# A change to a kernel

A Trainium2 kernel in raw Bass. Each change is traced through the code before it is run; then its result is given, and at the end why.

## The inputs

The reference program's inputs, by name, type and shape:

~~~text
x: float32 [3125, 256]
src: int32 [53125]
dst: int32 [53125]
edge_type_2: int32 [53125]
edge_weight: float32 [53125]
L0_gnn_W_rel: float32 [2, 256, 256]
L0_gnn_b_rel: float32 [2, 256]
L0_gnn_W_ih: float32 [1024, 256]
L0_gnn_b_ih: float32 [1024]
L0_gnn_b_hh: float32 [1024]
L0_gnn_W1: float32 [128, 256]
L0_gnn_b1: float32 [128]
L0_gnn_W2: float32 [128, 128]
L0_gnn_b2: float32 [128]
L0_gnn_W3: float32 [256, 128]
L0_gnn_b3: float32 [256]
L1_gnn_W1: float32 [256, 256]
L1_gnn_b1: float32 [256]
L1_gnn_W2: float32 [256, 256]
L1_gnn_b2: float32 [256]
L1_gnn_eps: float32 [1]
L1_gnn_offset: float32 [256]
L1_gnn_scale: float32 [256]
~~~

## The kernel

This version passes the check below. Parts that the changes do not touch are left out, as marked.

~~~python
from contextlib import ExitStack
import concourse.bass as bass
from concourse import mybir
P = 128
F32 = mybir.dt.float32
I32 = mybir.dt.int32
ALU = mybir.AluOpType
ACT = mybir.ActivationFunctionType
AX = mybir.AxisListType
GROUP = 8
ACCS = 4
LAG = 3
def gnn_kernel(nc, x, src, dst, edge_type_2, edge_weight, W_rel, b_rel, W_ih, b_ih, b_hh, W1, b1, W2, b2,
               W3, b3, G_W1, G_b1, G_W2, G_b2, G_eps, G_offset, G_scale, out):
    NODES, D = x.shape
    EDGES = src.shape[0]
    NT = -(-NODES // P)
    LAST = NODES - (NT - 1) * P
    ET = -(-EDGES // P)
    NG = ET // GROUP
    NPAIR = NG // 2
    ROWS = NT * P + P
    KD = D // P
    assert D == 256 and NG * GROUP == ET and NG % 2 == 0 and ET <= 512 and NPAIR == NT + 1
    assert ROWS == 26 * P and b1.shape[0] == P
    EC = -(-ET // P)
    FULL = (EC - 1) * P
    RT = ET - FULL
# ... lines 29 to 32 left out
    with ctx:
        def sb(name, shape, dt=F32):
            return ctx.enter_context(nc.sbuf_tensor(name, shape, dt))
        def sem(name):
            return ctx.enter_context(nc.semaphore(name))
        msg_table = nc.dram_tensor("msg_table", [2 * NODES + 1, D], F32).ap()
        g_table = nc.dram_tensor("g_table", [ROWS, D], F32).ap()
        acc = [nc.dram_tensor(f"acc{k}", [ROWS, D], F32).ap() for k in range(ACCS)]
        ident = sb("ident", [P, P])
# ... lines 42 to 46 left out
        ones = sb("ones", [P, P])
        minus_half = sb("minus_half", [P, 2])
        minus_one = sb("minus_one", [P, 1])
        ln_eps = sb("ln_eps", [P, 1])
        zeros = sb("zeros", [P, D])
# ... lines 52 to 58 left out
        w1T = sb("w1T", [P, KD, P])
        w2T = sb("w2T", [P, P])
        w3T = sb("w3T", [P, D])
        gw1 = sb("gw1", [P, KD, D])
        gw2 = sb("gw2", [P, KD, D])
        NB = 22
        bias_rows = sb("bias_rows", [NB, P])
        bias = sb("bias", [P, NB])
# ... lines 67 to 69 left out
        b3_row = sb("b3_row", [1, D])
        b2_row = sb("b2_row", [1, D])
        gb1_b = sb("gb1_b", [P, D])
# ... lines 73 to 76 left out
        aggT = sb("aggT", [P, KD, ROWS])
# ... lines 78 to 85 left out
        base_f = sb("base_f", [P, NG])
# ... lines 87 to 92 left out
        chk_row = sb("chk_row", [1, 4, NG])
# ... lines 94 to 101 left out
        mv = sb("mv", [P, 2, 2])
        veps = sb("veps", [P, 2])
        rstd = sb("rstd", [P, 2])
        nbias = sb("nbias", [P, 2])
        mrs = sb("mrs", [P, 2])
        hrow = sb("hrow", [P, D])
        hT = sb("hT", [P, KD, P])
# ... lines 109 to 113 left out
        oh = sb("oh", [P, 2, GROUP, P])
        tg = sb("tg", [P, 6, P])
        cell = sb("cell", [P, 2, P])
        tcell = sb("tcell", [P, 2, P])
        hn = sb("hn", [P, 2, P])
# ... lines 119 to 125 stand in the diff
        same = sb("same", [P, 2, GROUP, P])
        ohw = oh
# ... lines 128 to 132 left out
        m_sb = sb("m_sb", [P, 2, GROUP, P])
        hwin = sb("hwin", [P, 2, D])
        comb = sb("comb", [P, 2, GROUP, D])
        fa = [msgs[:, q].rearrange("p (k u) d -> p k u d", k=ACCS) for q in range(2)]
        def pair_of(buffer, slot):
            return buffer.rearrange("p a b -> p (a b)")[:, slot * 2 * D:(slot + 1) * 2 * D].rearrange("p (u d) -> p u d", u=2)
        f_s01 = pair_of(comb[:, 0], 0)
        f_s23 = [pair_of(comb[:, 0], 1 + q) for q in range(2)]
        f_tot = [pair_of(comb[:, 1], q) for q in range(2)]
# ... lines 142 to 147 stand in the diff
        s_xin = [sem(f"s_xin{i}") for i in range(3)]
        s_edges = sem("s_edges"); s_wrel = sem("s_wrel"); s_bias = sem("s_bias"); s_wts = sem("s_wts")
        s_pad = sem("s_pad"); s_zero = sem("s_zero"); s_zrow = sem("s_zrow"); s_aggz = sem("s_aggz")
# ... lines 151 to 158 left out
        s_stats = sem("s_stats"); s_aggr = sem("s_aggr"); s_veps = sem("s_veps"); s_rstd = sem("s_rstd"); s_nbias = sem("s_nbias")
        s_hrow = sem("s_hrow"); s_tr = sem("s_tr"); s_hT = sem("s_hT"); s_a = sem("s_a"); s_mid = sem("s_mid")
# ... lines 161 to 174 stand in the diff
        s_ohw = sem("s_ohw"); s_prior = sem("s_prior"); s_dup = sem("s_dup"); s_dupm = sem("s_dupm")
        s_sidx = sem("s_sidx"); s_m = sem("s_m"); s_mcopied = sem("s_mcopied"); s_comb = sem("s_comb")
        s_combsb = sem("s_combsb")
        s_hwin = [sem(f"s_hwin{b}") for b in range(2)]
        s_passed = sem("s_passed")
        s_scattered = [sem(f"s_scattered{k}") for k in range(ACCS)]
# ... lines 181 to 187 stand in the diff
        l_stored = [sem(f"l_stored{q}") for q in range(2)]
        go_aggr = sem("go_aggr"); go_scale = sem("go_scale"); go_gather = sem("go_gather")
        go_windows = sem("go_windows"); go_stage = sem("go_stage")
        block = ctx.enter_context(nc.Block())
        NPT = (NT + 1) // 2
        assert NT == 2 * NPT - 1 and NPT % 2 == 1
# ... lines 194 to 200 stand in the diff
            return e.value_load(ctrl[0:1, FLAG:FLAG + 1], min_val=0, max_val=1)
        @block.sync
        def _(sp):
# ... lines 204 to 246 left out
            sp.wait_ge(s_gidx, 1)
# ... lines 248 to 276 stand in the diff
                    clear_rows(i)
# ... lines 278 to 296 stand in the diff
                    stage_rows(i, 1)
                load_window(NPAIR - 1, 1)
                stage_rows(NPAIR - 1, 0)
                stage_rows(NPAIR - 1, 1)
            with sp.Else():
# ... lines 302 to 305 left out
                with sp.Fori(0, NG) as g:
# ... lines 307 to 316 stand in the diff
                        sp.dma_start(ix[:, 1, :], dst_i[:, bass.ds(i * (2 * GROUP) + b * GROUP, GROUP)]).then_inc(g_staged2, 16)
                        stage_rows(i, b)
            for k in range(ACCS):
                sp.wait_ge(s_scattered[k], 16 * (ET // ACCS))
            def load_sums(p, q, n):
                sp.wait_ge(l_tot, p + 1)
# ... lines 323 to 347 left out
        def _(pool):
# ... lines 349 to 394 left out
            def gather(table, index, b, signal, j0=0, j1=GROUP):
                for j in range(j0, j1):
                    pool.indirect_dma_start(msgs[:, b, j, :], None, table,
                                            bass.IndirectOffsetOnAxis(ap=ix[:, index, j:j + 1], axis=0)).then_inc(signal, 16)
            def scatter(i, b):
                pool.wait_ge(s_sstaged[b], i * 16 + 16)
                for j in range(GROUP):
# ... lines 402 to 423 stand in the diff
            flag = flag_of(pool)
            with pool.If(flag < 1):
                def gather_pair(i, v):
                    for b in range(2):
# ... lines 428 to 444 stand in the diff
                with pool.Fori(0, NG) as g:
                    pool.wait_ge(g_staged, g * 16 + 16)
                    pool.wait_ge(g_summed, g * NT)
# ... lines 448 to 457 stand in the diff
                        gather(g_table, 1, 1, g_gathered2)
                        scatter(i, b)
            pool.nop()
            def sum23(p, q, n):
                pool.wait_ge(f_loaded[q], (p - q) * (8 * ACCS) + 16 * ACCS)
                pool.wait_ge(l_tot, p + 1)
# ... lines 464 to 497 left out
        def _(act):
# ... lines 499 to 504 left out
            def norm_row(t):
                act.wait_ge(s_tr, t)
                act.wait_ge(s_nbias0, t + 1)
                act.activation(hrow[:, :], xr[:, bass.ds(t, 1), :].rearrange("p a d -> p (a d)"), ACT.Relu,
                               bias=nbias0[:, bass.ds(t, 1)], scale=rstd0[:, bass.ds(t, 1)]).then_inc(s_hrow, 1)
# ... lines 510 to 513 left out
            def mid(t, r):
                act.wait_ge(s_a, t * 2 + (r + 1))
                act.wait_ge(s_b, t * 2)
                for o in range(KD):
                    last = act.activation(midT[:, r, o, :], bank[2 + r][:, o * P:(o + 1) * P], ACT.Relu,
                                          bias=bias[:, 2 * r + o:2 * r + o + 1])
# ... lines 520 to 542 left out
            def gates(w):
                act.wait_ge(s_gates, w + 1)
                act.wait_ge(s_hn, w)
                for c in range(6):
                    half = c // 2 != 1
                    col = (0, 1, 4, 5, 6, 7)[c]
                    last = act.activation(tg[:, c, :], bank[2 + c // 4][:, (c % 4) * P:(c % 4 + 1) * P], ACT.Tanh,
                                          bias=(gate_half if half else gate_bias)[:, col:col + 1],
                                          scale=0.5 if half else 1.0)
                last.then_inc(s_tg, 1)
            def cell_tanh(w):
                act.wait_ge(s_cell, w + 1)
                act.wait_ge(s_hn, w)
                act.activation(tcell[:, :, :].rearrange("p k n -> p (k n)"), cell[:, :, :].rearrange("p k n -> p (k n)"),
                               ACT.Tanh, scale=0.5).then_inc(s_tcell, 1)
# ... lines 558 to 568 stand in the diff
                act.activation(hrow[:, :], xr[:, bass.ds(w, 1), :].rearrange("p a d -> p (a d)"), ACT.Relu,
                               bias=nbias[:, 1:2], scale=rstd[:, 1:2]).then_inc(s_hrow1, 1)
# ... lines 571 to 581 stand in the diff
                    cell_tanh(w)
                if v is not None:
                    norm_row1(v)
                if w is not None:
                    mlp1(w)
                if v is not None:
                    copy_hT1(v)
# ... lines 589 to 616 stand in the diff
                    copy_comb(i, 1)
                copy_m(NPAIR - 1, 1)
# ... lines 619 to 625 stand in the diff
                    copy_comb(i, 0)
                    copy_comb(i, 1)
            act.nop()
            def relu_turned(p, q, n):
                act.wait_ge(l_turned, p + 1)
# ... lines 631 to 658 left out
        def _(dve):
            def stats(v, n, which, applied, count, summed=None):
                dve.wait_ge(s_xin[0], 16)
                dve.wait_ge(applied, count)
                if summed is not None:
                    dve.wait_ge(s_xr, summed)
                dve.bn_stats(bst[:, which, :], v).then_inc(s_stats, 1)
# ... lines 666 to 671 stand in the diff
                dve.wait_ge(s_aggr0, t)
                dve.sem_inc(go_aggr, 1)
                dve.bn_stats(bst0[:, :], x_tile(t)).then_inc(s_stats0, 1)
                dve.wait_ge(s_stats0, t + 1)
                dve.sem_inc(go_aggr, 1)
# ... lines 677 to 693 left out
            def edge_columns():
# ... lines 695 to 701 left out
                def step(ins):
                    prep[0] += 1
                    ins.then_inc(s_prep, 1)
                    dve.wait_ge(s_prep, prep[0])
# ... lines 706 to 731 left out
                step(dve.tensor_tensor(chk_row[:, 0, 0:NG - 1], base_f[0:1, 1:NG], base_f[0:1, 0:NG - 1], ALU.is_lt))
                step(dve.tensor_reduce(chk_row[:, 1, 0:1], chk_row[:, 0, 0:NG - 1], AX.X, ALU.max))
                nw = NPAIR - LAG
# ... lines 735 to 740 stand in the diff
                dve.sem_inc(s_viol, 1)
# ... lines 742 to 745 left out
                dve.sem_inc(s_ctrl, 2)
# ... lines 747 to 787 left out
            def add_window(i, b):
                base = dve.value_load(ctrl[0:1, bass.ds(i * 2 + b, 1)], min_val=0, max_val=NODES - 1)
                dve.wait_ge(s_summed, i * 2 + (b + 3))
                dve.wait_ge(s_added, i * 2 + (b + 2))
                v = aggT[:, :, bass.ds(base, P)]
                dve.tensor_tensor(v, v, bank[b][:, 0:D].rearrange("p (k n) -> p k n", k=KD), ALU.add).then_inc(s_added, 1)
            def cell_c(w):
                dve.wait_ge(s_tg, w + 1)
                dve.wait_ge(s_tcell, w)
                dve.scalar_tensor_tensor(out=cell[:, :, :], in0=tg[:, 0:2, :], scalar=1.0, in1=tg[:, 2:4, :],
                                         op0=ALU.add, op1=ALU.mult).then_inc(s_cell, 1)
            def cell_h(w):
                dve.wait_ge(s_tcell, w + 1)
                dve.wait_ge(s_w1, w)
                dve.scalar_tensor_tensor(out=hn[:, :, :], in0=tg[:, 4:6, :], scalar=1.0, in1=tcell[:, :, :],
# ... lines 803 to 826 stand in the diff
                dve.wait_ge(s_same, i * 2 + (b + 1))
                dve.wait_ge(s_dup, i * 2 + b)
                dve.tensor_tensor(prior[:, :, :], same[:, b], earlier[:, :].unsqueeze(1).to_broadcast([P, GROUP, P]),
                                  ALU.mult).then_inc(s_prior, 1)
# ... lines 831 to 839 left out
            def weigh(i, b, what, sem_in, used):
                dve.wait_ge(sem_in, i * 2 + (b + 1))
                dve.wait_ge(*used(i, b))
                wcol = wT[:, bass.ds(i * (2 * GROUP) + b * GROUP, GROUP)].unsqueeze(2).to_broadcast([P, GROUP, P])
                dve.tensor_tensor(ohw[:, b], what, wcol, ALU.mult).then_inc(s_ohw, 1)
            dve.wait_ge(s_wT, 6)
            flag = flag_of(dve)
            with dve.If(flag < 1):
# ... lines 848 to 854 left out
                def node_round(i, w, v, more):
                    cell_c(w)
                    cell_h(w)
                    add_window(i, 0)
# ... lines 859 to 865 stand in the diff
                    residual(w)
# ... lines 867 to 893 stand in the diff
                group_round(NPAIR - 1, 1, False)
            with dve.Else():
                with dve.Fori(0, NG) as g:
                    with dve.Fori(0, NT) as w:
# ... lines 898 to 905 left out
                        dve.wait_ge(g_summed, k + 1)
                        dve.wait_ge(g_added, k)
                        v = aggT[:, :, bass.ds(w * P, P)]
                        dve.tensor_tensor(v, v, bank[0][:, 0:D].rearrange("p (k n) -> p k n", k=KD), ALU.add).then_inc(g_added, 1)
                with dve.Fori(0, NT) as w:
# ... lines 911 to 917 stand in the diff
                        sources(i, b, i * 2 + b)
                        same_source(i, b, used)
                        weigh(i, b, same[:, b], s_same, used)
                        scatter_rows(i, b)
            dve.nop()
            dve.sem_inc(l_tot, 2)
            def total(p, q, n):
                dve.wait_ge(f_loaded[q], (p - q) * (8 * ACCS) + 16 * ACCS)
# ... lines 926 to 934 stand in the diff
                for u in range(n):
# ... lines 936 to 939 left out
                dve.sem_inc(go_aggr, 1)
# ... lines 941 to 967 left out
        def _(pe):
# ... lines 969 to 1059 left out
                table_tile(t, False)
            table_tile(NT - 1, True)
# ... lines 1062 to 1078 stand in the diff
                    for k in range(KD):
                        last = pe.matmul(bank[2 + c // 4][:, (c % 4) * P:(c % 4 + 1) * P], ihT[:, c, k, :],
                                         aggT[:, k, bass.ds(w * P, P)], start=(k == 0), stop=(k == KD - 1))
                last.then_inc(s_gates, 1)
            def mlp1(w):
# ... lines 1084 to 1111 stand in the diff
                    gates(w)
                    mlp1(w)
                if v is not None:
                    turn1(v)
                    g_product(v)
# ... lines 1117 to 1184 stand in the diff
                    weights_of(i + 1, 0)
                    source_rows(i + 1, 1)
# ... lines 1187 to 1190 left out
            with pe.Else():
                with pe.Fori(0, NG) as g:
                    pe.wait_ge(g_gathered, g * (16 * GROUP) + 16 * GROUP)
                    pe.sem_inc(go_windows, 1)
# ... lines 1195 to 1201 stand in the diff
                    node_tile(None, w)
                pe.sem_inc(s_comb, 4)
                pe.wait_ge(s_grow, NT)
# ... lines 1205 to 1260 left out
~~~

## The check

Each version is built for the chip and then run in the instruction-level simulator with its race detector on. The run must end, and the outputs must be finite and agree with the reference within bounds. A version can fail by a data race, a semaphore race, a deadlock, NaN or inf, wrong values, a read of memory that it has not written, or a refusal by the build. The simulator fills memory that was never written with NaN and refuses most reads of bytes that still belong to an earlier tile. The race detector takes semaphore waits and drains, with what follows from them, as order. Queue order serves between TensorE's matmuls and transposes, except in the row-tile case below; on another engine it does not order a compute instruction's write after an earlier compute instruction's read, whatever the distance. It also counts as data races, when nothing orders them, two engines on one PSUM bank and 32-partition quadrant, reads included; two matmuls from different row tiles of one tiling mode into one bank and quadrant; and two Pool instructions in which different Q7 cores both read or both write the same 16 partitions, the cores being counted from each operand's start partition. A wait on an engine's compute instruction covers its earlier compute instructions. Most reads of SBUF or PSUM bytes last written under another tensor's name are refused, padding included.

## Change 1, to the kernel above

~~~diff
--- before.py
+++ after.py
@@ -119,7 +119,6 @@
         x1T = sb("x1T", [P, P])
         x2T = sb("x2T", [P, P])
         grow = sb("grow", [P, D])
-        gsc = sb("gsc", [P, D])
         onep = sb("onep", [P, 1])
         wloc = sb("wloc", [P, GROUP])
         scol = sb("scol", [P, 2, GROUP])
@@ -142,6 +141,7 @@
         f_rT = [pair_of(comb[:, 1], 2 + q) for q in range(2)]
         f_r = [pair_of(oh[:, 0], q) for q in range(2)]
         f_n = pair_of(oh[:, 1], 0)
+        f_own = pair_of(oh[:, 1], 1)
         f_q = [pair_of(same[:, 0], q) for q in range(2)]
         f_o = [pair_of(same[:, 1], q) for q in range(2)]
         bank = [ctx.enter_context(nc.psum_tensor(f"bank{i}", [P, 512], F32)) for i in range(8)]
@@ -161,14 +161,14 @@
         s_b = sem("s_b"); s_ysum = sem("s_ysum"); s_yrow = sem("s_yrow")
         s_ystored = [sem(f"s_ystored{r}") for r in range(2)]
         s_staged = [sem(f"s_staged{b}") for b in range(2)]
-        s_gathered = [sem(f"s_gathered{b}") for b in range(2)]
+        s_gathered = [[sem(f"s_gathered{b}{h}") for h in range(2)] for b in range(2)]
         s_oh = sem("s_oh"); s_summed = sem("s_summed"); s_added = sem("s_added")
         s_gates = sem("s_gates"); s_tg = sem("s_tg"); s_cell = sem("s_cell"); s_tcell = sem("s_tcell")
         s_hn = sem("s_hn"); s_w1 = sem("s_w1"); s_x1 = sem("s_x1"); s_w2 = sem("s_w2"); s_x2 = sem("s_x2")
         s_w3 = sem("s_w3"); s_xr = sem("s_xr"); s_hrow1 = sem("s_hrow1")
         s_tr1 = sem("s_tr1"); s_hT1 = sem("s_hT1"); s_g = sem("s_g"); s_grow = sem("s_grow"); s_gsc = sem("s_gsc")
         s_off = sem("s_off")
-        s_gstored = sem("s_gstored"); s_acc0 = sem("s_acc0")
+        s_gstored = [sem(f"s_gstored{n}") for n in range(2)]
         g_staged = sem("g_staged"); g_gathered = sem("g_gathered"); g_loc = sem("g_loc"); g_oh = sem("g_oh")
         g_summed = sem("g_summed"); g_added = sem("g_added")
         s_scol = sem("s_scol"); s_srow = sem("s_srow"); s_same = sem("s_same"); s_eq = sem("s_eq")
@@ -181,7 +181,7 @@
         s_sstaged = [sem(f"s_sstaged{b}") for b in range(2)]
         g_staged2 = sem("g_staged2"); g_gathered2 = sem("g_gathered2")
         f_loaded = [sem(f"f_loaded{q}") for q in range(2)]
-        l_s23 = sem("l_s23"); l_s01 = sem("l_s01"); l_tot = sem("l_tot"); l_turned = sem("l_turned")
+        l_s23 = sem("l_s23"); l_s01 = sem("l_s01"); l_own = sem("l_own"); l_tot = sem("l_tot"); l_turned = sem("l_turned")
         l_rT = sem("l_rT"); l_prod = sem("l_prod"); l_r = sem("l_r"); l_stats = sem("l_stats")
         l_aggr = sem("l_aggr"); l_veps = sem("l_veps"); l_rstd = sem("l_rstd"); l_mrs = sem("l_mrs")
         l_nbias = sem("l_nbias"); l_n = sem("l_n"); l_q = sem("l_q"); l_out = sem("l_out")
@@ -194,7 +194,9 @@
         X_LOADS = [(0, 3), (3, 10), (10, NT - 1)]
         LEAD = X_LOADS[0][1]
         MID = 8
-        N_CLEARED = 16 * (NT * (ACCS - 1) + ACCS + 2)
+        N_CLEARED = 16 * (NT * ACCS + ACCS + 1)
+        EARLY = NT - LAG
+        assert LAG == 3
         NSLOT = 7
         def flag_of(e):
             e.wait_ge(s_ctrl, 2)
@@ -248,29 +250,28 @@
             for b in range(2):
                 sp.dma_start(ix[:, b, :], gidx[:, b * GROUP:(b + 1) * GROUP]).then_inc(s_staged[b], 16)
             store_messages(NT - 1, LAST)
-            def store_g(w, rows):
+            def store_g(w):
                 sp.wait_ge(s_grow, w + 1)
-                sp.dma_start(g_table[bass.ds(w * P, P), :], grow[:, :]).then_inc(s_gstored, 16)
-                sp.wait_ge(s_gsc, w + 1)
-                sp.dma_start(acc[0][bass.ds(w * P, rows), :], gsc[0:rows, :]).then_inc(s_acc0, 16)
+                sp.dma_start(g_table[bass.ds(w * P, P), :], grow[:, :]).then_inc(s_gstored[w >= EARLY if isinstance(w, int) else 0], 16)
             def clear_rows(w):
-                for k in range(1, ACCS):
+                for k in range(ACCS):
                     sp.dma_start(acc[k][bass.ds(w * P, P), :], zeros[:, :]).then_inc(s_zero, 16)
             def clear_spare_rows():
                 for to in [acc[k][NT * P:ROWS, :] for k in range(ACCS)] + [g_table[NT * P:ROWS, :]]:
                     sp.dma_start(to, zeros[:, :]).then_inc(s_zero, 16)
-                sp.dma_start(acc[0][NODES:NT * P, :], zeros[0:NT * P - NODES, :]).then_inc(s_zero, 16)
-            def stage_rows(i, b):
+            def stage_rows(i, b, fresh=False):
                 sp.wait_ge(s_sidx, i * 2 + b + 1)
                 sp.sem_inc(go_stage, 1)
-                sp.wait_ge(s_passed, i * (2 * GROUP) + (b * GROUP + ACCS))
-                sp.sem_inc(go_stage, 1)
+                if not fresh:
+                    sp.wait_ge(s_passed, i * (2 * GROUP) + (b * GROUP + ACCS))
+                    sp.sem_inc(go_stage, 1)
                 sp.dma_start(sx[:, b, :], sidx[:, bass.ds(i * (2 * GROUP) + b * GROUP, GROUP)]).then_inc(s_sstaged[b], 16)
             flag = flag_of(sp)
             with sp.If(flag < 1):
                 def stage(i):
                     for b in range(2):
-                        sp.wait_ge(s_gathered[b], i * (16 * GROUP))
+                        for h in range(2):
+                            sp.wait_ge(s_gathered[b][h], i * (8 * GROUP))
                         sp.dma_start(ix[:, b, :], gidx[:, bass.ds(i * (2 * GROUP) + b * GROUP, GROUP)]).then_inc(s_staged[b], 16)
                 with sp.Fori(0, LAG + 1) as i:
                     stage(i + 1)
@@ -278,19 +279,29 @@
                 with sp.Fori(LAG + 1, NPAIR - 1) as i:
                     stage(i + 1)
                     clear_rows(i)
-                    store_g(i - (LAG + 1), P)
+                    store_g(i - (LAG + 1))
                 clear_spare_rows()
-                for w in range(NPAIR - LAG - 2, NT - 1):
-                    store_g(w, P)
-                store_g(NT - 1, LAST)
-                sp.wait_ge(s_gstored, 16 * NT)
-                sp.wait_ge(s_zero, N_CLEARED)
                 def load_window(i, b):
                     base = sp.value_load(ctrl[0:1, bass.ds(i * 2 + b, 1)], min_val=0, max_val=NODES - 1)
                     sp.wait_ge(s_comb, i * 4 + (2 * b + 2))
                     sp.dma_start(hwin[:, b, :], g_table[bass.ds(base, P), :]).then_inc(s_hwin[b], 16)
+                store_g(EARLY - 1)
+                sp.wait_ge(s_gstored[0], 16 * EARLY)
                 load_window(0, 0)
-                with sp.Fori(0, NPAIR - 1) as i:
+                load_window(0, 1)
+                sp.wait_ge(s_zero, N_CLEARED)
+                stage_rows(0, 0, fresh=True)
+                stage_rows(0, 1, fresh=True)
+                store_g(EARLY)
+                store_g(EARLY + 1)
+                load_window(1, 0)
+                stage_rows(1, 0)
+                store_g(NT - 1)
+                sp.wait_ge(s_gstored[1], 16 * (NT - EARLY))
+                load_window(1, 1)
+                load_window(2, 0)
+                stage_rows(1, 1)
+                with sp.Fori(2, NPAIR - 1) as i:
                     load_window(i, 1)
                     stage_rows(i, 0)
                     load_window(i + 1, 0)
@@ -307,10 +318,10 @@
                     sp.wait_ge(g_gathered, g * (16 * GROUP))
                     sp.dma_start(ix[:, 0, :], gidx[:, bass.ds(g * GROUP, GROUP)]).then_inc(g_staged, 16)
                 sp.wait_ge(s_zero, N_CLEARED)
-                with sp.Fori(0, NT - 1) as w:
-                    store_g(w, P)
-                store_g(NT - 1, LAST)
-                sp.wait_ge(s_gstored, 16 * NT)
+                with sp.Fori(0, EARLY) as w:
+                    store_g(w)
+                for w in range(EARLY, NT):
+                    store_g(w)
                 with sp.Fori(0, NPAIR) as i:
                     for b in range(2):
                         sp.wait_ge(g_gathered2, i * (32 * GROUP) + b * (16 * GROUP))
@@ -402,22 +413,13 @@
                     k = j % ACCS
                     if j % (GROUP // 2) == 0:
                         pool.wait_ge(s_combsb, i * 4 + (2 * b + j // (GROUP // 2) + 3))
-                    if k == 0:
-                        pool.wait_ge(s_acc0, 16 * NT)
                     pool.wait_ge(s_scattered[k], i * 64 + (32 * b + 16 * (j // ACCS)))
                     pool.sem_inc(s_passed, 1)
                     pool.indirect_dma_start(acc[k], bass.IndirectOffsetOnAxis(ap=sx[:, b, j:j + 1], axis=0),
                                             comb[:, b, j, :], None, compute_op=ALU.add).then_inc(s_scattered[k], 16)
-            def scale_bias(n, which):
-                pool.wait_ge(s_aggr, n + 1)
-                pool.sem_inc(go_scale, 1)
-                pool.tensor_scalar(veps[:, which:which + 1], mv[:, which, 1:2], 1e-5, None, ALU.add).then_inc(s_veps, 1)
+            def root(n):
                 pool.wait_ge(s_veps, n + 1)
-                pool.tensor_tensor(rstd[:, which:which + 1], veps[:, which:which + 1], minus_half[:, 0:1], ALU.pow).then_inc(s_rstd, 1)
-                pool.wait_ge(s_rstd, n + 1)
-                pool.sem_inc(go_scale, 1)
-                pool.tensor_scalar(nbias[:, which:which + 1], mv[:, which, 0:1], rstd[:, which:which + 1], -1.0,
-                                   ALU.mult, ALU.mult).then_inc(s_nbias, 1)
+                pool.tensor_tensor(rstd[:, 1:2], veps[:, 1:2], minus_half[:, 0:1], ALU.pow).then_inc(s_rstd, 1)
             for r in range(2):
                 pool.wait_ge(s_ystored[r], 16 * NT)
             pool.wait_ge(s_zrow, 16)
@@ -428,17 +430,19 @@
                         pool.wait_ge(s_staged[b], i * 16 + 16)
                         pool.wait_ge(s_summed, i * 2 + b + 1)
                         pool.sem_inc(go_gather, 1)
-                        gather(msg_table, b, b, s_gathered[b], 0, GROUP // 2)
+                        gather(msg_table, b, b, s_gathered[b][0], 0, GROUP // 2)
                         if b == 1 and v is not None:
-                            scale_bias(v, 1)
-                        gather(msg_table, b, b, s_gathered[b], GROUP // 2, GROUP)
+                            root(v)
+                        gather(msg_table, b, b, s_gathered[b][1], GROUP // 2, GROUP)
                 for i in range(LAG + 1):
                     gather_pair(i, None)
                 with pool.Fori(LAG + 1, NPAIR) as i:
                     gather_pair(i, i - (LAG + 1))
-                for w in range(NPAIR - LAG - 1, NT):
-                    scale_bias(w, 1)
-                with pool.Fori(0, NPAIR) as i:
+                for b in range(2):
+                    root(EARLY + b)
+                    scatter(0, b)
+                root(NT - 1)
+                with pool.Fori(1, NPAIR) as i:
                     scatter(i, 0)
                     scatter(i, 1)
             with pool.Else():
@@ -448,10 +452,11 @@
                     pool.sem_inc(go_gather, 1)
                     gather(msg_table, 0, 0, g_gathered)
                 with pool.Fori(0, NT) as w:
-                    scale_bias(w, 1)
+                    root(w)
                 with pool.Fori(0, NPAIR) as i:
                     for b in range(2):
-                        pool.wait_ge(s_gstored, 16 * NT)
+                        pool.wait_ge(s_gstored[0], 16 * EARLY)
+                        pool.wait_ge(s_gstored[1], 16 * (NT - EARLY))
                         pool.wait_ge(g_staged2, i * 32 + (16 * b + 16))
                         pool.wait_ge(s_comb, i * 4 + (2 * b + 4))
                         pool.sem_inc(go_gather, 1)
@@ -558,11 +563,11 @@
             def mlp1(w):
                 act.wait_ge(s_w1, w + 1)
                 act.wait_ge(s_w2, w)
-                act.activation(x1T[:, :], bank[4][:, 0:P], ACT.Relu, bias=bias[:, 20:21], scale=0.5).then_inc(s_x1, 1)
+                act.activation(x1T[:, :], bank[3][:, 2 * P:3 * P], ACT.Relu, bias=bias[:, 20:21], scale=0.5).then_inc(s_x1, 1)
             def mlp2(w):
                 act.wait_ge(s_w2, w + 1)
                 act.wait_ge(s_w3, w)
-                act.activation(x2T[:, :], bank[4][:, P:2 * P], ACT.Relu, bias=bias[:, 21:22]).then_inc(s_x2, 1)
+                act.activation(x2T[:, :], bank[3][:, 3 * P:4 * P], ACT.Relu, bias=bias[:, 21:22]).then_inc(s_x2, 1)
             def norm_row1(w):
                 act.wait_ge(s_tr1, w)
                 act.wait_ge(s_nbias, w + 1)
@@ -571,11 +576,12 @@
             def copy_hT1(w):
                 act.wait_ge(s_tr1, w + 1)
                 act.wait_ge(s_g, w)
-                act.copy(hT[:, :, :].rearrange("p k n -> p (k n)"), bank[6][:, 0:D]).then_inc(s_hT1, 1)
+                act.copy(hT[:, :, :].rearrange("p k n -> p (k n)"), bank[5][:, 0:D]).then_inc(s_hT1, 1)
             def g_rows(w):
                 act.wait_ge(s_gsc, w + 1)
-                act.wait_ge(s_gstored, w * 16)
-                act.copy(grow[:, :], bank[7][:, 0:D]).then_inc(s_grow, 1)
+                late = isinstance(w, int) and w > EARLY
+                act.wait_ge(s_gstored[late], (w - EARLY if late else w) * 16)
+                act.copy(grow[:, :], bank[5][:, D:2 * D]).then_inc(s_grow, 1)
             def node_tile(w, v):
                 if w is not None:
                     gates(w)
@@ -589,28 +595,54 @@
                     g_rows(v)
                 if w is not None:
                     mlp2(w)
-            def copy_m(i, b):
+            def copy_m(i, b, bk=2):
                 act.wait_ge(s_m, i * 2 + (b + 2))
                 act.wait_ge(s_comb, i * 4 + (2 * b + 2))
                 for c in range(2):
-                    last = act.copy(m_sb[:, b, 4 * c:4 * c + 4, :].rearrange("p j e -> p (j e)"), bank[2 + c][:, :])
+                    last = act.copy(m_sb[:, b, 4 * c:4 * c + 4, :].rearrange("p j e -> p (j e)"), bank[bk + c][:, :])
                 last.then_inc(s_mcopied, 1)
+            def copy_half(i, b, h, bk):
+                act.wait_ge(s_comb, i * 4 + (2 * b + h + 5))
+                act.wait_ge(s_passed, i * (2 * GROUP) + (b * GROUP + h * ACCS))
+                for c in range(2):
+                    last = act.copy(comb[:, b, 4 * h + 2 * c:4 * h + 2 * c + 2, :].rearrange("p j d -> p (j d)"), bank[bk + c][:, :])
+                last.then_inc(s_combsb, 1)
             def copy_comb(i, b):
-                for h in range(2):
-                    act.wait_ge(s_comb, i * 4 + (2 * b + h + 5))
-                    act.wait_ge(s_passed, i * (2 * GROUP) + (b * GROUP + h * ACCS))
-                    for c in range(2 * h, 2 * h + 2):
-                        last = act.copy(comb[:, b, 2 * c:2 * c + 2, :].rearrange("p j d -> p (j d)"), bank[4 + c][:, :])
-                    last.then_inc(s_combsb, 1)
+                copy_half(i, b, 0, 4)
+                copy_half(i, b, 1, 6)
             act.sem_inc(s_combsb, 2)
             flag = flag_of(act)
             with act.If(flag < 1):
                 node_tile(0, None)
-                with act.Fori(1, NT) as w:
+                with act.Fori(1, EARLY + 1) as w:
                     node_tile(w, w - 1)
-                node_tile(None, NT - 1)
-                copy_m(0, 0)
-                with act.Fori(0, NPAIR - 1) as i:
+                copy_m(0, 0, 6)
+                copy_half(0, 0, 0, 6)
+                w = EARLY + 1
+                gates(w)
+                cell_tanh(w)
+                copy_half(0, 0, 1, 0)
+                mlp1(w)
+                norm_row1(w - 1)
+                copy_hT1(w - 1)
+                copy_m(0, 1, 6)
+                mlp2(w)
+                g_rows(w - 1)
+                w = NT - 1
+                gates(w)
+                cell_tanh(w)
+                copy_half(0, 1, 0, 0)
+                mlp1(w)
+                copy_half(0, 1, 1, 6)
+                norm_row1(w - 1)
+                mlp2(w)
+                copy_hT1(w - 1)
+                g_rows(w - 1)
+                norm_row1(w)
+                copy_hT1(w)
+                copy_m(1, 0)
+                g_rows(w)
+                with act.Fori(1, NPAIR - 1) as i:
                     copy_m(i, 1)
                     copy_comb(i, 0)
                     copy_m(i + 1, 0)
@@ -619,7 +651,10 @@
                 copy_comb(NPAIR - 1, 0)
                 copy_comb(NPAIR - 1, 1)
             with act.Else():
-                with act.Fori(0, NT) as w:
+                with act.Fori(0, EARLY) as w:
+                    node_tile(w, None)
+                    node_tile(None, w)
+                for w in range(EARLY, NT):
                     node_tile(w, None)
                     node_tile(None, w)
                 with act.Fori(0, NPAIR) as i:
@@ -666,6 +701,8 @@
                 dve.wait_ge(s_stats, n + 1)
                 dve.sem_inc(go_aggr, 1)
                 dve.bn_aggr(mv[:, which, :], bst[:, which, :]).then_inc(s_aggr, 1)
+                dve.wait_ge(s_aggr, n + 1)
+                dve.tensor_scalar(veps[:, which:which + 1], mv[:, which, 1:2], 1e-5, None, ALU.add).then_inc(s_veps, 1)
             def x_tile(t):
                 return xr[:, bass.ds(t, 1), :].rearrange("p a d -> p (a d)")
             def stats0(t):
@@ -735,6 +772,8 @@
                 step(dve.scalar_tensor_tensor(out=chk_row[:, 2, 0:nw], in0=wbase[0:1, 0:nw], scalar=float(P),
                                               in1=base_f[0:1, 2 * LAG:NG:2], op0=ALU.add, op1=ALU.is_gt))
                 step(dve.tensor_reduce(chk_row[:, 1, 1:2], chk_row[:, 2, 0:nw], AX.X, ALU.max))
+                step(dve.scalar_tensor_tensor(out=chk_row[:, 1, 1:2], in0=base_f[0:1, 2:3], scalar=float((EARLY - 1) * P),
+                                              in1=chk_row[:, 1, 1:2], op0=ALU.is_gt, op1=ALU.add))
                 dve.tensor_copy(ctrl[0:1, 0:NG], base_f[0:1, :])
                 step(dve.tensor_tensor(chk_row[:, 1, 2:3], chk_row[:, 1, 0:1], chk_row[:, 1, 1:2], ALU.add))
                 step(dve.tensor_tensor(chk[0:1, 3:4], chk[0:1, 3:4], chk_row[:, 1, 2:3], ALU.add))
@@ -803,24 +842,28 @@
                                          op0=ALU.add, op1=ALU.mult).then_inc(s_hn, 1)
             def residual(w):
                 dve.wait_ge(s_w3, w + 1)
-                dve.tensor_tensor(x_tile(w), x_tile(w), bank[5][:, 0:D], ALU.add).then_inc(s_xr, 1)
+                dve.tensor_tensor(x_tile(w), x_tile(w), bank[4][:, 0:D], ALU.add).then_inc(s_xr, 1)
                 stats(x_tile(w), w, 1, s_hrow1, w, w + 1)
-            def open_acc(v):
+            def finish_scale(v):
+                dve.wait_ge(s_rstd, v + 1)
+                dve.scalar_tensor_tensor(out=nbias[:, 1:2], in0=mv[:, 1, 0:1], scalar=-1.0, in1=rstd[:, 1:2],
+                                         op0=ALU.mult, op1=ALU.mult).then_inc(s_nbias, 1)
+            def own_part(v):
                 dve.wait_ge(s_hrow1, v + 1)
                 dve.tensor_tensor(x_tile(v), x_tile(v), offset_b[:, :], ALU.add).then_inc(s_off, 1)
                 dve.wait_ge(s_g, v + 1)
-                dve.wait_ge(s_acc0, v * 16)
-                dve.scalar_tensor_tensor(out=gsc[:, :], in0=bank[7][:, 0:D], scalar=onep[:, 0:1], in1=gb1_b[:, :],
+                dve.scalar_tensor_tensor(out=aggT[:, :, bass.ds(v * P, P)], in0=bank[5][:, D:2 * D].rearrange("p (k n) -> p k n", k=KD),
+                                         scalar=onep[:, 0:1], in1=gb1_b[:, :].rearrange("p (k n) -> p k n", k=KD),
                                          op0=ALU.mult, op1=ALU.add).then_inc(s_gsc, 1)
             def sources(i, b, done):
                 dve.wait_ge(s_sidx, done)
                 dve.tensor_copy(scol[:, b, :], srcT[:, bass.ds(i * (2 * GROUP) + b * GROUP, GROUP)]).then_inc(s_scol, 1)
-            def same_source(i, b, used):
+            def same_source(i, b, used, bk=0):
                 dve.wait_ge(s_srow, i * 2 + (b + 1))
                 dve.wait_ge(*used(i, b))
                 dve.wait_ge(s_prior, i * 2 + b)
                 for c in range(2):
-                    last = dve.tensor_tensor(same[:, b, 4 * c:4 * c + 4, :], bank[c][:, :].rearrange("p (j e) -> p j e", e=P),
+                    last = dve.tensor_tensor(same[:, b, 4 * c:4 * c + 4, :], bank[bk + c][:, :].rearrange("p (j e) -> p j e", e=P),
                                              scol[:, b, 4 * c:4 * c + 4].unsqueeze(2).to_broadcast([P, 4, P]), ALU.is_equal)
                 last.then_inc(s_same, 1)
             def scatter_rows(i, b):
@@ -859,7 +902,8 @@
                     if more:
                         one_hot(i + 1, 0)
                     if v is not None:
-                        open_acc(v)
+                        finish_scale(v)
+                        own_part(v)
                     add_window(i, 1)
                     if more:
                         one_hot(i + 1, 1)
@@ -867,27 +911,51 @@
                 node_round(LAG, 0, None, True)
                 with dve.Fori(LAG + 1, NPAIR - 1) as i:
                     node_round(i, i - LAG, i - (LAG + 1), True)
-                node_round(NPAIR - 1, NPAIR - 1 - LAG, NPAIR - 2 - LAG, False)
-                for w in range(NPAIR - LAG, NT):
-                    cell_c(w)
-                    cell_h(w)
-                    open_acc(w - 1)
-                    residual(w)
-                open_acc(NT - 1)
                 used = lambda i, b: (s_m, i * 2 + b)
                 dve.sem_inc(s_m, 1)
-                sources(0, 0, 0)
-                def group_round(i, b, more):
-                    if more:
-                        sources(*((i, 1) if b == 0 else (i + 1, 0)), i * 2 + b)
+                def window_one_hot(i, b):
                     dve.wait_ge(*used(i, b))
                     dve.tensor_tensor(ohw[:, b], iota_row[:, :].unsqueeze(1).to_broadcast([P, GROUP, P]),
                                       loc[:, bass.ds(i * 2 + b, 1), :].rearrange("p a j -> p (a j)").unsqueeze(2).to_broadcast([P, GROUP, P]),
                                       ALU.is_equal).then_inc(s_eq, 1)
+                def group_round(i, b, more):
+                    if more:
+                        sources(*((i, 1) if b == 0 else (i + 1, 0)), i * 2 + b)
+                    window_one_hot(i, b)
                     same_source(i, b, used)
                     weigh(i, b, ohw[:, b], s_eq, used)
                     scatter_rows(i, b)
-                with dve.Fori(0, NPAIR - 1) as i:
+                i, w = NPAIR - 1, EARLY
+                sources(0, 0, 0)
+                sources(0, 1, 0)
+                cell_c(w)
+                cell_h(w)
+                same_source(0, 0, used, 6)
+                scatter_rows(0, 0)
+                add_window(i, 0)
+                window_one_hot(0, 0)
+                finish_scale(w - 1)
+                weigh(0, 0, ohw[:, 0], s_eq, used)
+                same_source(0, 1, used, 6)
+                own_part(w - 1)
+                scatter_rows(0, 1)
+                add_window(i, 1)
+                window_one_hot(0, 1)
+                residual(w)
+                weigh(0, 1, ohw[:, 1], s_eq, used)
+                for w in range(EARLY + 1, NT):
+                    cell_c(w)
+                    cell_h(w)
+                    if w == NT - 1:
+                        sources(1, 0, 1)
+                    finish_scale(w - 1)
+                    own_part(w - 1)
+                    residual(w)
+                group_round(1, 0, True)
+                finish_scale(NT - 1)
+                own_part(NT - 1)
+                group_round(1, 1, True)
+                with dve.Fori(2, NPAIR - 1) as i:
                     group_round(i, 0, True)
                     group_round(i, 1, True)
                 group_round(NPAIR - 1, 0, True)
@@ -911,7 +979,8 @@
                     cell_c(w)
                     cell_h(w)
                     residual(w)
-                    open_acc(w)
+                    finish_scale(w)
+                    own_part(w)
                 used = lambda i, b: (s_comb, i * 4 + (2 * b + 2))
                 with dve.Fori(0, NPAIR) as i:
                     for b in range(2):
@@ -926,9 +995,13 @@
                 dve.wait_ge(l_tot, p + 2)
                 dve.tensor_tensor(f_s01[:, 0:n, :], fa[q][:, 0, 0:n, :], fa[q][:, 1, 0:n, :], ALU.add).then_inc(l_s01, 1)
                 dve.wait_ge(l_s01, p + 1)
+                own = aggT[:, :, bass.ds(p * (2 * P), n * P)].rearrange("p k (u n) -> p u k n", u=n)
+                dve.tensor_tensor(f_own[:, 0:n, :].rearrange("p u (k n) -> p u k n", k=KD),
+                                  f_s01[:, 0:n, :].rearrange("p u (k n) -> p u k n", k=KD), own, ALU.add).then_inc(l_own, 1)
+                dve.wait_ge(l_own, p + 1)
                 dve.wait_ge(l_s23, p + 1)
                 dve.wait_ge(l_turned, p)
-                dve.tensor_tensor(f_tot[q][:, 0:n, :], f_s01[:, 0:n, :], f_s23[q][:, 0:n, :], ALU.add).then_inc(l_tot, 1)
+                dve.tensor_tensor(f_tot[q][:, 0:n, :], f_own[:, 0:n, :], f_s23[q][:, 0:n, :], ALU.add).then_inc(l_tot, 1)
             def row_stats(p, q, n):
                 dve.wait_ge(l_r, p + 1)
                 dve.wait_ge(l_aggr, p)
@@ -1062,17 +1135,22 @@
             pe.wait_ge(s_ysum, 2 * NT)
             pe.wait_ge(s_wT, 6)
             pe.sem_inc(s_summed, 2)
-            def sum_window(b, parts, signal):
+            def sum_tiles(b, parts, signal):
                 for k, j0, j1 in parts:
                     for j in range(j0, j1):
                         last = pe.matmul(bank[b][:, k * P:(k + 1) * P], msgs[:, b, j, k * P:(k + 1) * P], oh[:, b, j, :],
                                          start=(j == 0), stop=(j == GROUP - 1))
                 if signal is not None:
                     last.then_inc(signal, 1)
-            def ready(i, b):
-                pe.wait_ge(s_oh, i * 2 + (b + 1))
-                pe.wait_ge(s_gathered[b], i * (16 * GROUP) + 16 * GROUP)
-                pe.wait_ge(s_added, i * 2 + (b + 1))
+            def sum_half(i, b, h):
+                if h == 0:
+                    pe.wait_ge(s_oh, i * 2 + (b + 1))
+                    pe.wait_ge(s_added, i * 2 + (b + 1))
+                pe.wait_ge(s_gathered[b][h], i * (8 * GROUP) + 8 * GROUP)
+                if h == 0:
+                    sum_tiles(b, ((0, 0, GROUP // 2),), None)
+                else:
+                    sum_tiles(b, ((0, GROUP // 2, GROUP), (1, 0, GROUP)), s_summed)
             def gates(w):
                 pe.wait_ge(s_tg, w)
                 for c in range(6):
@@ -1084,28 +1162,27 @@
                 pe.wait_ge(s_hn, w + 1)
                 pe.wait_ge(s_x1, w)
                 for k in range(KD):
-                    last = pe.matmul(bank[4][:, 0:P], w1T[:, k, :], hn[:, k, :], start=(k == 0), stop=(k == KD - 1))
+                    last = pe.matmul(bank[3][:, 2 * P:3 * P], w1T[:, k, :], hn[:, k, :], start=(k == 0), stop=(k == KD - 1))
                 last.then_inc(s_w1, 1)
             def mlp2(w):
                 pe.wait_ge(s_x1, w + 1)
                 pe.wait_ge(s_x2, w)
-                pe.matmul(bank[4][:, P:2 * P], w2T[:, :], x1T[:, :], start=True, stop=True).then_inc(s_w2, 1)
+                pe.matmul(bank[3][:, 3 * P:4 * P], w2T[:, :], x1T[:, :], start=True, stop=True).then_inc(s_w2, 1)
             def mlp3(w):
                 pe.wait_ge(s_x2, w + 1)
                 pe.wait_ge(s_xr, w)
-                pe.matmul(bank[5][:, 0:D], ones[0:1, :], b3_row[:, :], start=True, stop=False)
-                pe.matmul(bank[5][:, 0:D], x2T[:, :], w3T[:, :], start=False, stop=True).then_inc(s_w3, 1)
+                pe.matmul(bank[4][:, 0:D], ones[0:1, :], b3_row[:, :], start=True, stop=False)
+                pe.matmul(bank[4][:, 0:D], x2T[:, :], w3T[:, :], start=False, stop=True).then_inc(s_w3, 1)
             def turn1(v):
                 pe.wait_ge(s_hrow1, v + 1)
-                pe.wait_ge(s_hT1, v)
+                pe.wait_ge(s_grow, v)
                 for k in range(KD):
-                    last = pe.transpose(bank[6][:, k * P:(k + 1) * P], hrow[:, k * P:(k + 1) * P], ident[:, :])
+                    last = pe.transpose(bank[5][:, k * P:(k + 1) * P], hrow[:, k * P:(k + 1) * P], ident[:, :])
                 last.then_inc(s_tr1, 1)
             def g_product(v):
                 pe.wait_ge(s_hT1, v + 1)
-                pe.wait_ge(s_grow, v)
                 for k in range(KD):
-                    last = pe.matmul(bank[7][:, 0:D], hT[:, k, :], gw1[:, k, :], start=(k == 0), stop=(k == KD - 1))
+                    last = pe.matmul(bank[5][:, D:2 * D], hT[:, k, :], gw1[:, k, :], start=(k == 0), stop=(k == KD - 1))
                 last.then_inc(s_g, 1)
             def node_tile(w, v):
                 if w is not None:
@@ -1117,68 +1194,108 @@
                 if w is not None:
                     mlp2(w)
                     mlp3(w)
-            def source_rows(i, b):
+            def source_rows(i, b, bk=0):
                 pe.wait_ge(s_scol, i * 2 + (b + 1))
                 pe.wait_ge(s_same, i * 2 + b)
                 for j in range(GROUP):
-                    last = pe.transpose(bank[j // 4][:, (j % 4) * P:(j % 4 + 1) * P],
+                    last = pe.transpose(bank[bk + j // 4][:, (j % 4) * P:(j % 4 + 1) * P],
                                         scol[:, b, j:j + 1].to_broadcast([P, P]), ident[:, :])
                 last.then_inc(s_srow, 1)
+            def half_out(i, b, h, lhs, rhs, bk):
+                for j in range(h * GROUP // 2, (h + 1) * GROUP // 2):
+                    last = pe.matmul(bank[bk + (j % 4) // 2][:, (j % 2) * D:(j % 2 + 1) * D], lhs(j), rhs(j), start=True, stop=True)
+                last.then_inc(s_comb, 1)
             def rows_out(i, b, lhs, rhs):
                 for h in range(2):
                     pe.wait_ge(s_combsb, i * 4 + (2 * b + h + 1))
-                    for j in range(h * GROUP // 2, (h + 1) * GROUP // 2):
-                        last = pe.matmul(bank[4 + j // 2][:, (j % 2) * D:(j % 2 + 1) * D], lhs(j), rhs(j), start=True, stop=True)
-                    last.then_inc(s_comb, 1)
+                    half_out(i, b, h, lhs, rhs, 4 + 2 * h)
             flag = flag_of(pe)
             with pe.If(flag < 1):
-                half0, half1 = (0, 0, GROUP), (1, 0, GROUP)
-                def both(i):
+                for i in range(LAG):
                     for b in range(2):
-                        ready(i, b)
-                        sum_window(b, (half0, half1), s_summed)
-                for i in range(LAG):
-                    both(i)
+                        sum_half(i, b, 0)
+                        sum_half(i, b, 1)
                 def node_round(i, w, v):
                     pe.wait_ge(s_added, i * 2 + 2)
                     gates(w)
-                    ready(i, 0)
-                    sum_window(0, (half0, half1), s_summed)
+                    sum_half(i, 0, 0)
+                    sum_half(i, 0, 1)
                     mlp1(w)
                     if v is not None:
                         turn1(v)
-                    ready(i, 1)
-                    sum_window(1, (half0,), None)
+                    sum_half(i, 1, 0)
                     if v is not None:
                         g_product(v)
                     mlp2(w)
-                    sum_window(1, (half1,), s_summed)
+                    sum_half(i, 1, 1)
                     mlp3(w)
                 node_round(LAG, 0, None)
-                with pe.Fori(LAG + 1, NPAIR) as i:
+                with pe.Fori(LAG + 1, NPAIR - 1) as i:
                     node_round(i, i - LAG, i - (LAG + 1))
-                pe.wait_ge(s_added, NG + 2)
-                for w in range(NPAIR - LAG, NT):
-                    node_tile(w, w - 1)
-                node_tile(None, NT - 1)
-                pe.sem_inc(s_comb, 4)
-                pe.wait_ge(s_grow, NT)
-                def weights_of(i, b):
+                def weights_of(i, b, bk=2):
                     pe.wait_ge(s_same, i * 2 + (b + 1))
                     pe.wait_ge(s_ohw, i * 2 + (b + 1))
                     pe.wait_ge(s_mcopied, i * 2 + b)
                     for j in range(GROUP):
-                        last = pe.matmul(bank[2 + j // 4][:, (j % 4) * P:(j % 4 + 1) * P], ohw[:, b, j, :], same[:, b, j, :],
+                        last = pe.matmul(bank[bk + j // 4][:, (j % 4) * P:(j % 4 + 1) * P], ohw[:, b, j, :], same[:, b, j, :],
                                          start=True, stop=True)
                     last.then_inc(s_m, 1)
+                def window_half(b, h, bk):
+                    pe.wait_ge(s_mcopied, b + 1)
+                    pe.wait_ge(s_hwin[b], 16)
+                    half_out(0, b, h, lambda j: m_sb[:, b, j, :], lambda j: hwin[:, b, :], bk)
+                pe.sem_inc(s_comb, 4)
+                i, w = NPAIR - 1, EARLY
+                pe.wait_ge(s_added, i * 2 + 2)
+                gates(w)
+                source_rows(0, 0, 6)
+                sum_half(i, 0, 0)
+                sum_half(i, 0, 1)
+                mlp1(w)
+                turn1(w - 1)
+                source_rows(0, 1, 6)
+                sum_half(i, 1, 0)
+                g_product(w - 1)
+                mlp2(w)
+                pe.wait_ge(s_same, 2)
+                weights_of(0, 0, 6)
+                sum_half(i, 1, 1)
+                mlp3(w)
+                window_half(0, 0, 6)
+                w = EARLY + 1
+                pe.wait_ge(s_added, NG + 2)
+                gates(w)
+                window_half(0, 1, 0)
+                mlp1(w)
+                turn1(w - 1)
+                pe.wait_ge(s_combsb, 2 + 1)
+                weights_of(0, 1, 6)
+                mlp2(w)
+                g_product(w - 1)
+                mlp3(w)
+                w = NT - 1
+                gates(w)
+                pe.wait_ge(s_combsb, 2 + 2)
+                window_half(1, 0, 0)
+                mlp1(w)
+                window_half(1, 1, 6)
+                mlp2(w)
+                turn1(w - 1)
+                g_product(w - 1)
+                mlp3(w)
+                pe.wait_ge(s_combsb, 2 + 3)
+                source_rows(1, 0)
+                turn1(w)
+                weights_of(1, 0)
+                g_product(w)
+                source_rows(1, 1)
+                pe.wait_ge(s_xr, NT)
+                pe.wait_ge(s_grow, NT)
                 def window_rows(i, b):
                     pe.wait_ge(s_mcopied, i * 2 + (b + 1))
                     pe.wait_ge(s_hwin[b], i * 16 + 16)
                     rows_out(i, b, lambda j: m_sb[:, b, j, :], lambda j: hwin[:, b, :])
-                source_rows(0, 0)
-                weights_of(0, 0)
-                source_rows(0, 1)
-                with pe.Fori(0, NPAIR - 1) as i:
+                with pe.Fori(1, NPAIR - 1) as i:
                     weights_of(i, 1)
                     source_rows(i + 1, 0)
                     window_rows(i, 0)
@@ -1195,7 +1312,7 @@
                     with pe.Fori(0, NT) as w:
                         pe.wait_ge(g_oh, g * NT + w + 1)
                         pe.wait_ge(g_added, g * NT + w)
-                        sum_window(0, ((0, 0, GROUP), (1, 0, GROUP)), g_summed)
+                        sum_tiles(0, ((0, 0, GROUP), (1, 0, GROUP)), g_summed)
                 pe.wait_ge(g_added, NG * NT)
                 with pe.Fori(0, NT) as w:
                     node_tile(w, None)
~~~

### Trace

1. Hunks in order:
   - `gsc` goes; `f_own` becomes slot 1 of `oh[:, 1]`.
   - `s_gathered` splits by half and `s_gstored` in two; `s_acc0` goes; `l_own` is new; `EARLY` and `N_CLEARED` are set.
   - SP: `store_g`, `clear_rows` over four accumulators, `fresh` staging, a prologue for pairs 0 and 1.
   - Pool: `scale_bias` shrinks to `root`; scatter loses its `s_acc0` wait; pair 0 is peeled.
   - ACT: x1/x2 move to bank 3, hT and g to bank 5; `copy_half`; a peeled tail.
   - DVE: `veps` in `stats`, `finish_scale`, `own_part` into `aggT`, one more flag term, a peeled tail, `total` adds `own`.
   - PE: `sum_half`, banks renumbered, a peeled tail.

2. Constants. `ROWS == 26 * P` gives NT=25, NPAIR=26, NG=52, EARLY=22. Clears: 25 tiles × 4, plus 4+1 spare = 105 DMAs, and `N_CLEARED` is 16×105. `s_gstored[0]` receives w=0..20 from `Fori(4, 25)` plus `store_g(21)`: 22×16, equal to `16 * EARLY`. `s_gstored[1]` receives w=22,23,24: 48. Both totals agree. The Else clears are on lines 302 to 305, left out.

3. Does an early window read a g row not yet stored? `load_window(0,0)`, `(0,1)` and `(1,0)` follow only the wait for tiles 0..21, rows 0..2815. The new flag term tests `base_f[2] > 21*128 = 2688`, and the monotonic check bounds groups 0 and 1 too. The last row is 2688+127=2815. Stores of tiles 22 and 23 therefore cannot overlap these loads. `load_window(1,1)` follows `s_gstored[1] >= 48`.

4. `grow` reuse. `g_rows(22)` has late False and waits `s_gstored[0] >= 352`; w=23 waits `[1] >= 16`; w=24 waits 32. Each covers exactly the previous store.

5. Gather halves. Four DMAs of 16 make 64 = `8 * GROUP` per half and pair. `stage` waits both halves and `sum_half(i,b,h)` its own. Sum order is k=0 j 0..3, k=0 j 4..7, then k=1. The Trainium skill's PSUM page says that a starting matmul clears the bits of its whole bank and quadrants; k=1 starts only after k=0 is complete. Between the two halves for b=1 PE writes banks 5, 3, and in the tail 6 and 7, never bank 1. No partial sum is lost.

6. Bank 3 now holds gates c=4,5 in columns 0..255, x1 and x2 beyond. Can PE write it while ACT reads? `mlp1` waits `s_hn`, after the tanh reads; `mlp2` waits `s_x1`; `mlp3` waits `s_x2 >= w+1` and precedes the next `gates` in every PE sequence. Bank 5: `turn1(v)` waits `s_grow >= v`; `g_product` waits `s_hT1`; DVE waits `s_g`; ACT's `g_rows` waits `s_gsc`. One user at a time.

7. Normalisation. `stats(n)` waits `s_hrow1 >= n`, reached only after `norm_row1(n-1)`, which waited `s_nbias`, hence `finish_scale(n-1)` and `root(n-1)`. So `mv`, `veps`, `rstd` and `nbias` are free before rewriting. The new `veps` instruction waits `s_aggr`. `root` runs for v=0..21 in `gather_pair`, then 22, 23, 24.

8. `own_part(v)` writes `aggT` tile v. PE's `gates(v)` read precedes `g_product(v)`, which `s_g` covers. Could a later `add_window` hit tile v? The flag keeps pair i's base at or above (i-2)·128. At i=24, v=20, the base is at least tile 22; at i=25, v=21, tile 23. No overlap. `total` reads it through f_loaded, behind SP's loads and `s_grow`, so the DVE read is ordered after the DVE write. Layout: partition is node and column is k·128+n on both sides.

9. `f_own`: `l_s01` precedes its write and `l_own` its read. The next `f_s01` write waits `l_tot >= p+2`; with the initial 2, that is the previous total, so both temporary buffers are free. Slot 1 of `oh[:, 1]` is columns 512..1023, clear of `f_n`. Operands have three free dimensions and legal steps.

10. Tail w=22 on PE. `source_rows(0,0)` fills banks 6,7; `source_rows(0,1)` waits `s_same >= 1`; `weights_of(0,0,6)` comes after `s_same >= 2`. `copy_m(0,0)` raises `s_mcopied` to 1, then `window_half(0,0,6)` overwrites. Each reuse follows its reader. `ohw` is `oh`: DVE writes `window_one_hot(0,0)` only after `add_window(25,0)` waited `s_summed >= 53`, and (0,1) after 54, so PE has finished reading those one-hots.

11. Tail w=23. `window_half(0,1,0)` uses banks 0,1 after `s_added >= 54`. `weights_of(0,1,6)` waits `s_combsb >= 3`, the copy out of banks 6,7. At w=24, `window_half(1,0,0)` waits `s_combsb >= 4`; `window_half(1,1,6)` waits `s_mcopied >= 2`; `source_rows(1,0)` waits 5. ACT matches: `s_comb` 5,6,7,8 with banks 6,0,0,6.

12. Deadlock? Pool runs root(22), scatter(0,0), root(23), scatter(0,1), root(24). scatter(0,0) needs `s_combsb` 3 and 4, both available before `norm_row1(22)`. `copy_half(0,1,1)` waits `s_passed >= 12`, which scatter(0,0) can supply with or without an initial offset. scatter(0,1) needs 5 and 6, copied before `norm_row1(23)`, and root(23) already precedes it. `stage_rows(1,0)` stands before `store_g(24)`: it needs `s_sidx >= 3` from `group_round(1,0)`, which needs `source_rows(1,0)` after `mlp3(24)`, none needing that store. Its `s_passed >= 20` needs at most scatter(0,1). Then `copy_m(1,0)` needs `weights_of(1,0)`, before PE's `g_product(24)`. `g_rows(24)` waits 32, already met by tile 23. The chain advances.

13. Handover to `Fori(1, ...)`. `rows_out(1,0)` waits `s_combsb` 5 and 6, and banks 4,5 are free after `s_xr >= 25` and `s_grow >= 25`. `load_window(2,0)` waits `s_comb >= 10`, fed by `window_rows(1,0)` with hwin already at 32. SP and DVE counts join at pair 2, Pool and ACT counts at pair 1.

14. Removed `s_acc0` wait: scatter still waits `s_sstaged`, whose staging follows `s_zero >= N_CLEARED`, so clearing precedes accumulation. `fresh` skips only a wait protecting a never-used `sx` slot.

15. The riskiest new access is the reuse of banks 6,7 and 0,1 during the last three node tiles; the `s_added`, `s_same`, `s_mcopied` and `s_combsb` waits close it. No fault stands in the printed lines, so a pass is forecast; the remaining doubt lies in the omitted scatter-row and table lines.

Verdict before the run: it passes the check (chance of passing: 85 in 100).

### Result

The version passed the check.

## Why change 1 passed

A near version deadlocked:

~~~text
DeadlockException: Deadlock detected!
simulate(): machine quiescent with 8 timeline(s) still parked — deadlock:
  Core 0: DVE waits for an instruction of its own.
  The program has branches, so an instruction said to be still to come may never run.
  Core 0: DVE is stuck at I-2971 (TensorTensor, kernel.py:866): s_prior (Sem189) is 0 and must be >= 1. DVE I-2982 (TensorTensor, kernel.py:872) would add 1, but comes 7 instructions after this wait, on the same engine; 9 more instructions would add to it.
[cut]
~~~

From that version to this one:

~~~diff
--- before.py
+++ after.py
@@ -932,11 +932,11 @@
                 cell_h(w)
                 same_source(0, 0, used, 6)
+                scatter_rows(0, 0)
                 add_window(i, 0)
                 window_one_hot(0, 0)
                 finish_scale(w - 1)
+                weigh(0, 0, ohw[:, 0], s_eq, used)
                 same_source(0, 1, used, 6)
-                weigh(0, 0, ohw[:, 0], s_eq, used)
                 own_part(w - 1)
-                scatter_rows(0, 0)
                 scatter_rows(0, 1)
                 add_window(i, 1)
~~~

The place most easily broken is the hand-ordered DVE sequence for pair 0 inside the last window round. `same_source` opens with three waits, the last of them `dve.wait_ge(s_prior, i * 2 + b)`, and the only printed increment of `s_prior` is in `scatter_rows`, on the same engine. So `same_source(0, 1, used, 6)` needs `s_prior` at 1, which only `scatter_rows(0, 0)` can supply. The passing order issues it directly after `same_source(0, 0, used, 6)`. There its printed waits are already met: `s_same` at 1 comes from that call and `s_dup` needs 0.

The near version put `same_source(0, 1, used, 6)` before `scatter_rows(0, 0)`. Its message says exactly this: DVE I-2971 needs `s_prior` >= 1 while it is 0, and I-2982, which would add 1, comes later on the same engine. The deciding rule comes from the code's wait and increment, with the message confirming it; the PSUM page likewise calls VectorE's queue strict FIFO. DVE cannot pass its own wait.

`weigh(0, 0, ...)` also moved, but `s_prior` does not depend on it; that move alone was not run. The other bank and count handovers hold as printed, with the omitted lines covered only by the passing run.

On a chip. No chip run of this version is shown, and a pass in the simulator leaves that open.

The trace in hindsight. The forecast was right. No single step decided it: steps 10 to 13 closed the bank and count handovers, but none tested `s_prior`, the DVE-to-itself wait on which the near version deadlocked. Step 12 followed SP, Pool, ACT and PE and left DVE's own order out.

Step 12 is false in "with or without an initial offset". scatter(0,0) adds 8 to `s_passed`, so it alone reaches 12 only with a start value of at least 4; without one, the first half of scatter(0,1) would have to add the rest. Its "needs at most scatter(0,1)" holds, but only with a start value of at least 4: two scatters alone give 16, not 20. The start value is in left-out lines; the old kernel's `stage_rows(0, 0)` wait for 4 before any scatter implies that it is at least 4.

Step 8 used `wbase`, whose filling is left out. Step 14 is false in "skips only a wait": `fresh` also skips the second `sp.sem_inc(go_stage, 1)`, though no printed line waits on `go_stage`. The pass settles step 15's doubt about the omitted scatter-row lines for the simulated run.

To carry over. When rounds on one in-order engine are unrolled and interleaved by hand, list for each helper the semaphores that the same engine both waits on and increments, and check that every supplier call is issued before its waiter.
